# A change to a kernel

A Trainium2 kernel in raw Bass. Each change is traced through the code before it is run; then its result is given, and at the end why.

## The inputs

From the reference program:

~~~python
kernel_name = 'mk_metaformer_d1_conv_nchw1024_r2_1088f7'
~~~

The reference program's inputs, by name, type and shape:

~~~text
x: float32 [4, 512, 24, 24]
L0_conv_global_token: float32 [1, 1, 128]
L0_conv_in_proj_w: float32 [512, 128]
L0_conv_conv_w: float32 [256, 4]
L0_conv_conv_b: float32 [256]
L0_conv_x_proj_w: float32 [40, 256]
L0_conv_dt_proj_w: float32 [256, 8]
L0_conv_dt_proj_b: float32 [256]
L0_conv_A_log: float32 [256, 16]
L0_conv_D: float32 [256]
L0_conv_out_proj_w: float32 [128, 256]
L0_ffn_gate_w: float32 [8, 512]
L0_ffn_w1: float32 [8, 512, 1024]
L0_ffn_w2: float32 [8, 1024, 512]
L0_ffn_w3: float32 [8, 512, 1024]
L0_ffn_sw1: float32 [1, 512, 1024]
L0_ffn_sw2: float32 [1, 1024, 512]
L0_ffn_sw3: float32 [1, 512, 1024]
~~~

## The kernel

This version passes the check below. Parts that the changes do not touch are left out, as marked.

~~~python
import concourse.bass as bass
from concourse import mybir
from contextlib import ExitStack
def kernel_body(nc, x, token, in_w, conv_w, conv_b, xp_w, dtp_w, dtp_b,
                                     A_log, D_skip, out_w, gate_w, w1, w2, w3, sw1, sw2, sw3, out):
    fp32, bf16, i32 = mybir.dt.float32, mybir.dt.bfloat16, mybir.dt.int32
    ALU, ACT, AX = mybir.AluOpType, mybir.ActivationFunctionType, mybir.AxisListType
    ds = bass.ds
    P = 128
    B, C, H, W = x.shape
    R = 2
    RR = R * R
    PIX = H * W
    HALF = in_w.shape[0] // 2 // P
    NS = A_log.shape[1]
# ... lines 16 to 21 left out
    T = CP * RR
    NCH = B * JC
# ... lines 24 to 32 left out
    PH = 8
    WRING = 3
    BATCH = 3
# ... lines 36 to 46 left out
    NPH = NS // 2
# ... lines 48 to 57 left out
    with ctx:
        def sb(name, shape, dt=fp32):
            return ctx.enter_context(nc.sbuf_tensor(name, shape, dt))
        def sem(name):
            return ctx.enter_context(nc.semaphore(name))
# ... lines 63 to 112 left out
        yd = sb("yd", [P, HALF, T])
# ... lines 114 to 153 left out
        pair = [ctx.enter_context(nc.psum_tensor(f"pair{k}", [P, 2, 512], fp32)) for k in range(3)]
        single = [ctx.enter_context(nc.psum_tensor(f"single{k}", [P, 512], fp32)) for k in range(2)]
        bank = [pair[k // 2][:, k % 2, :] for k in range(6)] + [single[k][:, :] for k in range(2)]
        Yt, Dt = bank[0], pair[2]
# ... lines 158 to 172 left out
        e_w1 = [sem(f"e_piece_loaded{k}") for k in range(WRING)]
        e_w2 = [sem(f"e_batch_loaded{k}") for k in range(4)]
        e_ps = sem("e_piece_in_psum")
        e_h1, e_sil = sem("e_h1_copied"), sem("e_silu")
        e_act, e_y = sem("e_gated"), sem("e_y_added")
        f_mean, f_cen, f_sq, f_var, f_ln, f_rsq = (sem("f_" + n) for n in
                                                   "mean centred squared var ln rsqrt".split())
        f_st = sem("f_variance_copied")
        f_mc, b_mc = sem("f_mean_copied"), sem("b_mean_copied")
        f_y2 = sem("f_rsqrt_squared")
        f_nw = sem("f_newton_step")
        f_seq = sem("f_seq_written")
        f_hist = sem("f_hist_copied")
        f_ups, f_zps = sem("f_u_in_psum"), sem("f_z_in_psum")
        f_u, f_zc = sem("f_u_silu"), sem("f_z_copied")
        f_z = sem("f_z_silu")
        f_bcps, f_dtps = sem("f_bc_in_psum"), sem("f_dt_in_psum")
        f_hi, f_res, f_mid, f_lo = (sem("f_bc_" + n) for n in "hi residue mid lo".split())
        f_rank = sem("f_rank_copied")
        f_abs = sem("f_abs_relu")
        f_exp = sem("f_exp")
        f_ln1 = sem("f_ln1p")
        f_one, f_e1 = sem("f_one_plus"), sem("f_one_plus_less_1")
        f_dt1 = sem("f_dt_step")
        f_dt, f_dtu = sem("f_dt"), sem("f_dtu")
        m_B = sem("m_B_in_psum")
        m_dA = sem("m_dA")
        m_C = [sem("m_C_loaded" + str(r)) for r in range(2)]
        m_dts, m_dtus = sem("m_dt_stored"), sem("m_dtu_stored")
        m_dtR = [sem("m_dt_spread" + str(h)) for h in range(HALF)]
        m_dtuR = [sem("m_dtu_spread" + str(h)) for h in range(HALF)]
        f_cr, f_cst = sem("f_c_rows_copied"), sem("f_c_rows_stored")
        m_dBu0, m_dBu = sem("m_dBu_half0"), sem("m_dBu")
        m_h0, m_h = sem("m_h_half0_scanned"), sem("m_h_scanned")
# ... lines 207 to 212 stand in the diff
        b_st = sem("b_variance_copied")
        b_y2 = sem("b_rsqrt_squared")
        b_nw = sem("b_newton_step")
        b_xn = sem("b_normalised")
        b_tr, b_rows, b_lps, b_log = (sem("b_" + n) for n in
                                      "transposed rows_copied logits_in_psum logits".split())
        b_out = [sem("b_rows_stored0"), sem("b_rows_stored1")]
        r_ch = sem("routing_step")
        r_exp = sem("r_exp")
        r_ps = sem("r_counts_in_psum")
        r_cp = sem("r_counts_copied")
        r_done = sem("routed")
        r_place = sem("r_places_known")
        r_sc, r_tab, r_idx = sem("r_slots_scattered"), sem("r_slots_loaded"), sem("r_slot_tokens_cast")
        r_gix, r_aix = sem("r_gather_index"), sem("r_add_index")
        t_xps, t_xT = sem("t_x_transposed"), sem("t_xT_copied")
        t_h, t_silu, t_act = sem("t_h_in_psum"), sem("t_silu"), sem("t_act")
        t_aps, t_aT = sem("t_act_transposed"), sem("t_actT_copied")
        t_yps, t_y = sem("t_y_in_psum"), sem("t_y_copied")
        t_g = [sem("t_x_gathered0"), sem("t_x_gathered1")]
        t_add = [sem("t_y_added0"), sem("t_y_added1")]
        c_ld = [sem(f"c_sum_loaded{b}") for b in range(B)]
        c_ps, c_x = sem("c_transposed"), sem("c_added")
        c_out = sem("c_out_stored")
        u12 = u2[:, :, :].rearrange("p k t -> p (k t)")
        xin = [u12[:, k * C:(k + 1) * C] for k in range(2)]
        xT = [zz[:, k * C:(k + 1) * C].rearrange("p (r t) -> p r t", r=RR) for k in range(2)]
        sil = [XA[:, k * 512:(k + 1) * 512] for k in range(2)]
        act = [sp4[:, k * 512:(k + 1) * 512] for k in range(2)]
        actT = [sp4[:, (2 + k) * 512:(3 + k) * 512].rearrange("p (k t) -> p k t", k=4) for k in range(2)]
        yout = [sp4[:, (4 + k) * 512:(5 + k) * 512] for k in range(2)]
        ysum = [WALL[0:CP, b * JC * C:(b + 1) * JC * C].rearrange("p (j c) -> p j c", j=JC) for b in range(B)]
        rt = [WS0[0:CP, k * NCH * E:(k + 1) * NCH * E] for k in range(6)]
        cmp3 = WS0[0:CP, 1536:1536 + NCH * E * E]
# ... lines 247 to 266 left out
        def after(eng, s, count):
            if not (isinstance(count, int) and count <= 0):
                eng.wait_ge(s, count)
# ... lines 270 to 290 left out
        def _(sp):
# ... lines 292 to 338 left out
            def load_batch(n):
                first = BATCH * n % (3 * PH)
                sp.dma_start(wr2[:, n % 4, :, :, :].rearrange("p n k m -> p n (k m)"),
                             wsd[first:first + BATCH].rearrange("s p m -> p s m")).then_inc(e_w2[n % 4], 16)
# ... lines 343 to 367 left out
            def spread_dt(g, k, h):
                sp.wait_ge(m_dts, 16 * (HALF * g + h + 1))
                sp.sem_inc(s_sp_passed, 1)
                after(sp, m_dA, NS * (g - 1) + (h + 1) * NPH)
                spread_rows(dtR, k, 0, h, m_dtR[h])
            def spread_dtu(g, k, h):
                sp.wait_ge(m_dtus, 16 * (HALF * g + h + 1))
                sp.sem_inc(s_sp_passed, 1)
                after(sp, m_dBu, NS * (g - 1) + (h + 1) * NPH)
# ... lines 377 to 388 left out
            def batch(b, first, last):
                for j in range(JC):
                    g, k = b * JC + j, j % 2
                    front = not (last and j == JC - 1)
                    def weights(at):
                        for q in range(PH):
                            if FETCH_AT[j % GC][q] == at and not first and not (last and j == JC - 1 and q + WRING >= PH):
# ... lines 396 to 403 left out
                    if not (first and j < 3):
# ... lines 405 to 420 left out
                    if first and j < 4:
                        pieces_of_shared(j)
                    if first and 0 < j < 5:
                        zero_rows(5 * (j - 1), min(5 * j, TOK // P + 1))
                    if first and j == 4:
# ... lines 426 to 441 left out
            sp.wait_ge(m_y, NPH * NCH)
# ... lines 443 to 477 left out
        def _(pool):
# ... lines 479 to 509 left out
            def softplus_tail(n, g, k):
# ... lines 511 to 522 left out
                    pool.tensor_tensor(dt[:, h, :], dt[:, h, :], relx[:, h, :], ALU.add).then_inc(f_dt, 1)
                if n in (7, 8):
                    h = n - 7
                    if h == 0:
                        pool.wait_ge(f_dt, HALF * (g + 1))
                        pool.wait_ge(f_u, 2 * g + 2)
                    pool.tensor_tensor(dtu[:, h, :], dt[:, h, :], u[k][:, h, :], ALU.mult).then_inc(f_dtu, 1)
            def newton(g, stat, st_sem, y2_sem, nw_sem):
                pool.wait_ge(st_sem, g + 1)
                pool.wait_ge(y2_sem, g + 1)
                pool.tensor_tensor(stat[:, 3, :], stat[:, 3, :], stat[:, 0, :], ALU.mult).then_inc(nw_sem, 1)
                pool.wait_ge(nw_sem, 3 * g + 1)
                on_a_count()
                pool.tensor_scalar(stat[:, 3, :], stat[:, 3, :], -0.5, 1.5, ALU.mult, ALU.add).then_inc(nw_sem, 1)
                pool.wait_ge(nw_sem, 3 * g + 2)
                pool.tensor_tensor(stat[:, 3, :], stat[:, 3, :], stat[:, 2, :], ALU.mult).then_inc(nw_sem, 1)
            def history(g, k, start):
                after(pool, f_zps, 2 * (g - 1))
                if start:
                    on_a_count()
                    pool.tensor_copy(seq[k][:, 0:HIST], tokh[:, :]).then_inc(f_hist, 1)
                else:
                    pool.wait_ge(f_seq, g)
                    on_a_count()
                    pool.tensor_copy(seq[k][:, 0:HIST], seq[1 - k][:, T:T + HIST]).then_inc(f_hist, 1)
            def sequence(g, k):
                pool.wait_ge(f_nw, 3 * g + 3)
                after(pool, f_zps, 2 * (g - 1))
                pool.wait_ge(f_cen, g + 1)
                sview = seq[k][:, HIST:].rearrange("p (h a w e) -> p a e h w", h=HC, a=R, w=W)
                cview = cen.rearrange("p (a e) (h w) -> p a e h w", a=R, h=HC)
                rview = st[:, 3, :].rearrange("p (h w) -> p h w", h=HC).unsqueeze(1).to_broadcast([P, R, HC, W])
                for a in range(R):
                    done = pool.tensor_tensor(sview[:, a], cview[:, a], rview, ALU.mult)
                done.then_inc(f_seq, 1)
# ... lines 558 to 563 stand in the diff
                                   ALU.mult).then_inc(b_xn, 1)
            def centre(b, j, mean, mc_sem, copied, done, dst, free, count):
                pool.wait_ge(mc_sem, copied)
                after(pool, free, count)
                on_a_count()
                pool.tensor_tensor(dst, xchunk(b, j), mean[:, :].unsqueeze(1).to_broadcast([P, RR, CP]),
                                   ALU.subtract).then_inc(done, 1)
            def front_centre(g, b, j):
                centre(b, j, mcp, f_mc, g - 1, f_cen, cen, f_seq, g)
            def back_centre(g, b, j):
                pool.wait_ge(b_mc, g + 1)
                on_a_count()
                pool.tensor_tensor(xn(j), xchunk(b, j), mcp2[:, :].unsqueeze(1).to_broadcast([P, RR, CP]),
                                   ALU.subtract).then_inc(b_cen, 1)
            pool.wait_ge(s_in, 16 * 14)
            history(0, 0, True)
            newton(0, st, f_st, f_y2, f_nw)
            sequence(0, 0)
            history(1, 1, False)
            newton(1, st, f_st, f_y2, f_nw)
            sequence(1, 1)
            low_part(0, 0)
            front_centre(2, 0, 2)
            for n in range(NS):
                softplus_tail(n, 0, 0)
            def batch(b, first, last):
                for j in range(JC):
                    g, k = b * JC + j, j % 2
                    front = not (last and j == JC - 1)
# ... lines 593 to 598 stand in the diff
                        m = n % RING
                        pool.wait_ge(m_h, i + 1)
                        if n == 0:
                            pool.wait_ge(m_C[k], 16 * NQ * (b * (JC // 2) + j // 2 + 1))
                        after(pool, m_y, NPH * g + (n - RING) // 2 + 1)
                        pool.tensor_tensor(hC[m], hs[:, (NS * j + n) % HRING, :, :],
                                           Cs[k][:, n % NPH // 2, :].unsqueeze(1).to_broadcast([P, HALF, T]),
                                           ALU.mult).then_inc(m_hC, 1)
                        if front1 and n == 1:
                            newton(g + 2, st, f_st, f_y2, f_nw)
                        if front1 and n == 2:
                            history(g + 2, k, j == JC - 2)
# ... lines 611 to 616 stand in the diff
                            back_centre(g - 2, lb, lj)
                        if front0 and n == 10:
                            front_centre(g + 3, b if j < JC - 3 else b + 1, (j + 3) % JC)
                        if late and n == 14:
                            newton(g - 2, st2, b_st, b_y2, b_nw)
# ... lines 622 to 627 stand in the diff
            normalise(NCH - 2, JC - 2)
            back_centre(NCH - 1, B - 1, JC - 1)
            newton(NCH - 1, st2, b_st, b_y2, b_nw)
            normalise(NCH - 1, JC - 1)
            pool.wait_ge(r_place, 1)
            pool.wait_ge(s_slots, 16)
            for g in range(NCH):
                for s in range(2):
                    pool.indirect_dma_start(
                        out=slots, out_offset=bass.IndirectOffsetOnAxis(ap=dsti[:, s, g:g + 1], axis=0),
                        in_=pk[:, s, g, :], in_offset=None).then_inc(r_sc, 16)
            pool.wait_ge(r_sc, 16 * 2 * NCH)
            pool.dma_start(tab[:, :, :].rearrange("p t a -> p (t a)"), slots.rearrange("(p t) a -> p (t a)", p=P)).then_inc(r_tab, 16)
            pool.wait_ge(r_tab, 16)
            pool.tensor_copy(tabi[:, :], tab[:, :, 0]).then_inc(r_idx, 1)
            pool.wait_ge(r_idx, 1)
            pool.wait_ge(s_zero, 16 * 5)
            pool.wait_ge(m_du, HALF * NCH)
            pool.wait_ge(b_out[0], 16 * (NCH // 2))
            pool.wait_ge(b_out[1], 16 * (NCH // 2))
            def gather(t, k):
                if not (isinstance(t, int) and t < 2):
                    pool.wait_ge(t_xps, t - 1)
                on_a_count()
                pool.tensor_copy(gix[:, k:k + 1], tabi[:, ds(t, 1)]).then_inc(r_gix, 1)
                pool.wait_ge(r_gix, t + 1)
                on_a_count()
                pool.indirect_dma_start(out=xin[k], out_offset=None, in_=xrows,
                                        in_offset=bass.IndirectOffsetOnAxis(ap=gix[:, k:k + 1], axis=0)).then_inc(t_g[k], 16)
            def add_rows(t, k):
                after(pool, t_add[1 - k], (t + k) * 8)
                on_a_count()
                pool.tensor_copy(aix[:, k:k + 1], tabi[:, ds(t, 1)]).then_inc(r_aix, 1)
                pool.wait_ge(t_y, t + 1)
# ... lines 662 to 678 left out
        def _(sc):
# ... lines 680 to 692 left out
            def z_copy(g, r, h):
                sc.wait_ge(f_zps, 2 * g + h + 1)
                if h == 0:
                    after(sc, b_yd, 2 * (g - 1))
                nsc.activation(z[r][:, h, :], M1[:, 0:T], ACT.Copy).then_inc(f_zc, 1)
            def silu_z(g, r):
                sc.wait_ge(f_zc, 2 * g + 2)
                nsc.activation(z[r][:, :, :], z[r][:, :, :], ACT.Silu).then_inc(f_z, 1)
            def bc_hi(g, k):
                sc.wait_ge(f_bcps, g + 1)
                after(sc, m_B, NPH * (g - 1))
                after(sc, f_dtps, 2 * g)
                nsc.activation(dtr[:, :], M0[RK:RK + RANK, 0:T], ACT.Copy).then_inc(f_rank, 1)
                nsc.activation(S[k][:, :], M0[0:3 * BC, 0:T], ACT.Copy).then_inc(f_hi, 1)
                after(sc, f_cst, 16 * g)
                nsc.activation(bcrow[:, :], M0[0:BC, 0:T], ACT.Copy).then_inc(f_cr, 1)
            def bc_mid(g, k):
                sc.wait_ge(f_res, g + 1)
                nsc.activation(S[k][0:2 * BC, :], Rm[:, :], ACT.Copy).then_inc(f_mid, 1)
# ... lines 712 to 718 left out
            def exps(g):
                sc.wait_ge(f_abs, 2 * g + 2)
                after(sc, m_dts, 16 * HALF * g)
                after(sc, m_dtus, 16 * HALF * g)
                nsc.activation(expx[:, :, :], absx[:, :, :], ACT.Exp, scale=-1.0).then_inc(f_exp, 1)
                sc.wait_ge(f_exp, g + 1)
                nsc.activation(onex[:, :, :], expx[:, :, :], ACT.Identity, bias=1.0).then_inc(f_one, 1)
                nsc.preload_act_table_set("natural_log")
                nsc.activation(lnx[:, :, :], expx[:, :, :], ACT.Ln, bias=1.0).then_inc(f_ln1, 1)
                sc.wait_ge(f_one, g + 1)
                nsc.activation(onex[:, :, :], onex[:, :, :], ACT.Copy, bias=-1.0).then_inc(f_e1, 1)
                exp_and_ln()
            def square(g, cen_done, sq_done, src, dst, var_done):
                sc.wait_ge(cen_done, g + 1)
                after(sc, var_done, g)
                nsc.activation(dst, src, ACT.Square).then_inc(sq_done, 1)
            def rsqrt(g, stat, st_sem, ln_sem, rsq_sem, y2_sem, free, count):
                sc.wait_ge(st_sem, g + 1)
                nsc.activation(stat[:, 1, :], stat[:, 0, :], ACT.Ln).then_inc(ln_sem, 1)
                sc.wait_ge(ln_sem, g + 1)
                after(sc, free, count)
                nsc.activation(stat[:, 2, :], stat[:, 1, :], ACT.Exp, scale=-0.5).then_inc(rsq_sem, 1)
                sc.wait_ge(rsq_sem, g + 1)
                nsc.activation(stat[:, 3, :], stat[:, 2, :], ACT.Square).then_inc(y2_sem, 1)
            def front_rsqrt(g):
                rsqrt(g, st, f_st, f_ln, f_rsq, f_y2, f_seq, g)
            def back_rsqrt(g):
                rsqrt(g, st2, b_st, b_ln, b_rsq, b_y2, b_xn, g)
            def mean_copy(g, dst, ps, mean_sem, mc_sem, cen_sem):
                sc.wait_ge(mean_sem, g + 1)
                after(sc, cen_sem, g)
                nsc.activation(dst[:, :], ps, ACT.Copy).then_inc(mc_sem, 1)
            def out_copy(g, b, j):
                sc.wait_ge(b_ops, g + 1)
                ov = M0[:, 0:T].rearrange("p (h a w e) -> p a e h w", h=HC, a=R, w=W)
                for a in range(R):
# ... lines 755 to 760 stand in the diff
                nsc.activation(rows[:, :], ps[0:CP, :], ACT.Copy).then_inc(b_rows, 1)
            def logits(g, ps):
                sc.wait_ge(b_lps, g + 1)
                dst = Lg[:, g, :] if isinstance(g, int) else Lg[:, ds(g, 1), :].rearrange("p a e -> p (a e)")
                nsc.activation(dst, ps[0:CP, 0:E], ACT.Copy).then_inc(b_log, 1)
            def h1_copy(G, q, ps):
                sc.wait_ge(e_ps, 3 * PH * G + q + 1)
                nsc.activation(act8[:, q, :], ps, ACT.Copy).then_inc(e_h1, 1)
            def shared_silu(G):
                sc.wait_ge(e_h1, PH * (G + 1))
                nsc.activation(act8[:, :, :], act8[:, :, :], ACT.Silu).then_inc(e_sil, 1)
            def y_to_x(G, b, half, r, ps):
                sc.wait_ge(e_ps, 3 * PH * G + 2 * PH + 2 * r + 2)
                nsc.activation(xgroup(b, half, r), ps, ACT.Copy).then_inc(e_y, 1)
            def carry_pair(g, j, q):
                i = NS * g + 2 * q
                s = (NS * j + 2 * q) % HRING
                sc.wait_ge(m_h, i + 2)
                nsc.activation(carry[:, 2 * q:2 * q + 2, :], hs[:, s:s + 2, :, T - 1], ACT.Copy).then_inc(m_carry, 1)
            sc.wait_ge(s_setup, SETUP + 1)
            for h in range(HALF):
                nsc.activation(u[1][:, h, 0:1], M0[:, h:h + 1], ACT.Silu, bias=cb[:, h:h + 1])\
                   .then_inc(s_setup, 1)
            sc.wait_ge(s_setup, SETUP + 4)
            nsc.activation(S[1][:, 0:1], M0[0:3 * BC, 4:5], ACT.Copy)
            nsc.activation(dtr[:, 0:1], M0[RK:RK + RANK, 4:5], ACT.Copy).then_inc(s_setup, 1)
            sc.wait_ge(s_setup, SETUP + 6)
            nsc.activation(S[1][0:2 * BC, 0:1], Rm[:, 0:1], ACT.Copy).then_inc(s_setup, 1)
            sc.wait_ge(s_setup, SETUP + 9)
            for h in range(HALF):
                nsc.activation(absx[:, h, 0:1], M0[:, 12 + h:13 + h], ACT.Abs, bias=db[:, h:h + 1])
                nsc.activation(relx[:, h, 0:1], M0[:, 12 + h:13 + h], ACT.Relu, bias=db[:, h:h + 1])\
                   .then_inc(s_setup, 1)
            sc.wait_ge(s_setup, SETUP + 11)
# ... lines 795 to 813 left out
            def batch(b, first, last):
                for j in range(JC):
# ... lines 816 to 819 left out
                    late = not (first and j < 2)
                    behind = not (first and j == 0)
                    late3 = not (first and j < 3)
                    bb, bj = (b if j else b - 1), (j - 1) % JC
                    lj = (j - 2) % JC
                    for n in range(NS):
                        i = NS * g + n
                        h, q, c = n // NPH, n % NPH // 2, 2 * (n % 2)
                        if q == 0 and c == 0:
                            sc.wait_ge(m_dtR[h], 16 * NQ * (g + 1))
                        after(sc, m_h, i - AHEAD + 1)
                        for e in range(2):
                            a = nsc.activation(dA[(NS * j + n) % AHEAD][:, e, :], dtR[:, h * NQ + c + e, :], ACT.Exp,
                                               scale=AnR[:, c + e, h, q:q + 1])
                        a.then_inc(m_dA, 1)
                        if n % 2 == 0:
                            if n >= HRING:
                                carry_pair(g, j, (n - HRING) // 2)
                            elif not (first and j == 0):
                                carry_pair(g - 1, (j - 1) % JC, (n + NS - HRING) // 2)
                        if front1 and n == 1:
                            square(g + 2, f_cen, f_sq, cen, sq, f_var)
                        if not first:
                            G, phase = group_of(b, j), j % GC
                            for q in range(PH):
                                if phase == H1_OUT[q] // NS and n == H1_OUT[q] % NS:
                                    h1_copy(G, q, E1)
                        if n == 2:
                            if front:
                                silu_u(g + 1, 1 - k)
                            silu_z(g, k)
                            if not first and j % GC == 1:
                                shared_silu(group_of(b, j))
                            exp_and_ln()
                        if front and n == 4:
                            bc_hi(g + 1, 1 - k)
                        if front and n == 5:
# ... lines 857 to 862 stand in the diff
                            abs_relu(g + 1, 0)
                            exps(g + 1)
                        if front and n == 8:
                            bc_mid(g + 1, 1 - k)
                        if front and n == 12:
                            z_copy(g + 1, (j + 1) % 2, 0)
                        if front and n == 14:
                            z_copy(g + 1, (j + 1) % 2, 1)
                        if n == 10:
                            if late:
                                sc.wait_ge(b_mean, g - 1)
                            if late3:
                                logits(g - 3, M1)
                            if late:
                                mean_copy(g - 2, mcp2, M1[:, STAT:STAT + CP], b_mean, b_mc, b_cen)
                        if late and n == 14:
                            square(g - 2, b_cen, b_sq, xn(lj), sq2, b_var)
                        if n == 11:
                            if behind:
                                out_copy(g - 1, bb, bj)
                            if front0:
                                mean_copy(g + 3, mcp, M0[:, STAT:STAT + CP], f_mean, f_mc, f_cen)
                        if late3 and n == 3:
                            back_rsqrt(g - 3)
# ... lines 887 to 892 stand in the diff
            h1_copy(L0, 0, EE[0])
            out_copy(NCH - 1, B - 1, JC - 1)
            square(NCH - 2, b_cen, b_sq, xn(JC - 2), sq2, b_var)
            h1_copy(L0, 1, EE[1])
            mean_copy(NCH - 1, mcp2, M0[:, STAT:STAT + CP], b_mean, b_mc, b_cen)
            back_rsqrt(NCH - 2)
            rows_copy(NCH - 3, 1, bank[4])
            h1_copy(L0, 2, EE[0])
            square(NCH - 1, b_cen, b_sq, xn(JC - 1), sq2, b_var)
            h1_copy(L0, 3, EE[1])
            h1_copy(L0, 4, EE[0])
            back_rsqrt(NCH - 1)
            h1_copy(L0, 5, EE[1])
            rows_copy(NCH - 2, 0, bank[5])
            logits(NCH - 2, bank[0])
            h1_copy(L0, 6, EE[0])
            h1_copy(L0, 7, EE[1])
            logits(NCH - 1, M0)
            rows_copy(NCH - 1, 1, bank[4])
            sc.wait_ge(r_ch, 2)
            nsc.activation(rt[1], rt[0], ACT.Exp).then_inc(r_exp, 1)
            shared_silu(L0)
            for r in range(RR):
                y_to_x(L0, B - 1, 0, r, EE[r % 2])
            for q in range(PH):
                h1_copy(L1, q, EE[q % 2])
            shared_silu(L1)
            for r in range(RR):
                y_to_x(L1, B - 1, 1, r, EE[r % 2])
            def xT_copy(t, k):
                sc.wait_ge(t_xps, t + 1)
                nsc.activation(xT[k].rearrange("p r t -> p (r t)"), bank[4][:, :], ACT.Copy).then_inc(t_xT, 1)
            def silu(t, q):
                sc.wait_ge(t_h, 2 * t + q + 1)
# ... lines 927 to 929 left out
            def y_copy(t, k):
# ... lines 931 to 933 left out
                nsc.activation(yout[k], bank[7][:, :], ACT.Copy).then_inc(t_y, 1)
            def tile(t, k, behind=True, ahead=True):
# ... lines 936 to 939 left out
                if behind:
                    y_copy(t - 1, 1 - k)
            sc.wait_ge(b_yd, 2 * NCH)
            sc.wait_ge(m_dtus, 16 * HALF * NCH)
            xT_copy(0, 0)
            tile(0, 0, behind=False)
# ... lines 946 to 954 left out
        def _(v):
            nv = nc.vector
            v.wait_ge(s_setup, 1)
            nv.tensor_scalar(An[:, :, :], An[:, :, :], -1.0, None, ALU.mult).then_inc(s_setup, 1)
            for h in range(HALF):
                for tap in range(TAPS):
                    last = nv.tensor_scalar(wsc[h][:, tap, :], in_raw[:, h, :], cw[:, h, tap:tap + 1], None, ALU.mult)
# ... lines 962 to 964 left out
            for h in range(HALF):
                dg = nv.tensor_scalar(Dg[:, h, :], ident[:, :], Dk[:, h:h + 1], None, ALU.mult)
# ... lines 967 to 981 left out
            v.wait_ge(s_setup, SETUP + 13)
            nv.scalar_tensor_tensor(out=onex[:, :, 0], in0=onex[:, :, 0], scalar=-1.0, in1=expx[:, :, 0],
                                    op0=ALU.add, op1=ALU.subtract).then_inc(s_setup, 1)
            v.wait_ge(s_setup, SETUP + 14)
            nv.tensor_tensor(lnx[:, :, 0], lnx[:, :, 0], onex[:, :, 0], ALU.subtract).then_inc(s_setup, 1)
            v.wait_ge(s_setup, SETUP + 15)
            nv.tensor_tensor(lnx[:, :, 0], lnx[:, :, 0], relx[:, :, 0], ALU.add).then_inc(s_setup, 1)
            v.wait_ge(s_setup, SETUP + 16)
            nv.tensor_tensor(lnx[:, :, 0], lnx[:, :, 0], u[1][:, :, 0], ALU.mult).then_inc(s_setup, 1)
            v.wait_ge(s_setup, SETUP + 18)
            nv.tensor_copy(du0[:, :, :].rearrange("p c h -> p (c h)"), M0[:, 32:32 + NQ * HALF]).then_inc(s_setup, 1)
            v.wait_ge(s_setup, SETUP + 19)
            h0v = h0[:, :, :].rearrange("p (h q s) e -> p h q s e", h=HALF, q=NQ)
            for h in range(HALF):
                for c in range(NQ):
                    last = nv.tensor_scalar(h0v[:, h, :, c // 2, c % 2], M0[:, 16:16 + NQ], du0[:, c, h:h + 1], None, ALU.mult)
            last.then_inc(s_setup, 1)
            def variance(g, stat, var_sem, st_sem, nw_sem, ps, eps):
                v.wait_ge(var_sem, g + 1)
                after(v, nw_sem, 3 * g)
                nv.tensor_scalar(stat[:, 0, :], ps, eps, None, ALU.add).then_inc(st_sem, 1)
            def front_variance(g, ps):
                variance(g, st, f_var, f_st, f_nw, ps, EPS_C)
            def back_variance(g, ps):
                variance(g, st2, b_var, b_st, b_nw, ps, EPS_T)
            def centre(g, b, j, mean_sem, done, dst, ps, free, count):
                v.wait_ge(mean_sem, g + 1)
                after(v, free, count)
                nv.tensor_tensor(dst, xchunk(b, j), ps.unsqueeze(1).to_broadcast([P, RR, CP]),
                                 ALU.subtract).then_inc(done, 1)
            def residue(g, k):
                v.wait_ge(f_hi, g + 1)
                v.wait_ge(f_cr, g + 1)
                v.wait_ge(f_rank, g + 1)
# ... lines 1016 to 1026 stand in the diff
                nv.tensor_tensor(act8[:, q, :], act8[:, q, :], ps, ALU.mult).then_inc(e_act, 1)
            v.wait_ge(s_setup, TOKEN_DONE)
            v.wait_ge(s_x0, 16)
            for g in range(2):
                centre(g, 0, g, f_mean, f_cen, cen, bank[g][:, 0:CP], f_seq, g)
                front_variance(g, bank[2 + g][:, 0:CP])
            v.wait_ge(s_w2, 16)
            for r in range(RR):
                last = nv.tensor_copy(w2p[:, r * IK * P:(r + 1) * IK * P].rearrange("p (k m) -> p k m", k=IK),
                                      hs_all[:, 0:IK * C].rearrange("p (k m r) -> p r k m", k=IK, r=RR)[:, r, :, :])
            last.then_inc(s_w2p, 1)
            residue(0, 0)
            v.wait_ge(s_x, 16 * (B - 1))
            def batch(b, first, last):
                for j in range(JC):
                    g, k = b * JC + j, j % 2
                    front = not (last and j == JC - 1)
                    front1 = not (last and j >= JC - 2)
                    front0 = not (last and j >= JC - 3)
                    late = not (first and j < 2)
                    behind = not (first and j == 0)
                    bb, bj = (b if j else b - 1), (j - 1) % JC
                    for n in range(NS):
                        i = NS * g + n
                        m = (NS * j + n) % HRING
                        h, ph, c = n // NPH, n // 2, 2 * (n % 2)
                        Bq = Bb[ph % 2]
                        stat = Bq[:, STAT:STAT + CP]
                        if n % 2 == 0:
                            v.wait_ge(m_B, NPH * g + ph + 1)
                        if front1 and n == 0:
                            front_variance(g + 2, stat)
                        if late and n == 14:
                            back_variance(g - 2, stat)
                        if n % NPH == 0:
                            v.wait_ge(m_dtuR[h], 16 * NQ * (g + 1))
                        dBu = (Dt[:, 0, 0:T], Dt[:, 1, 0:T])
                        after(v, m_h0, i)
                        nv.tensor_tensor(dBu[0], dtuR[:, h * NQ + c, :], Bq[:, 0:T], ALU.mult).then_inc(m_dBu0, 1)
                        after(v, m_h, i)
# ... lines 1067 to 1076 stand in the diff
                            r = Y_OUT.index(n)
                            v.wait_ge(e_ps, 3 * PH * group_of(b, j) + 2 * PH + 2 * r + 2)
                            xv = xgroup(b - 1, j // GC, r)
                            nv.tensor_tensor(xv, xv, E1, ALU.add).then_inc(e_y, 1)
                        v.wait_ge(m_dA, i + 1)
                        after(v, m_hC, i - HRING + 1)
                        after(v, m_carry, NPAIR * g + (n - HRING) // 2 + 1)
                        for e in range(2):
                            init = (h0 if j == 0 else carry)[:, n, e:e + 1]
                            v.wait_ge((m_dBu0, m_dBu)[e], i + 1)
                            scan = nv.tensor_tensor_scan(hs[:, m, e, :], dA[(NS * j + n) % AHEAD][:, e, :],
# ... lines 1088 to 1094 stand in the diff
            def link(ins):
                step[0] += 1
                ins.then_inc(r_ch, 1)
                v.wait_ge(r_ch, step[0])
            Lv = Lg[:, :, :]
            ge, eg = "p (g e) -> p g e", "p (e g) -> p e g"
            q0, q1, q2, q3, q4, q5 = rt
            def g3(t):
                return t.rearrange(ge, e=E)
            def wide(t):
                return t.unsqueeze(2).to_broadcast([CP, NCH, E])
            mx = small[:, 0, 0:NCH]
            c4 = cmp3.rearrange("p (g e f) -> p g e f", e=E, f=E)
            q4i = smalli2[:, :]
            til, end, base, one8 = (small[:, a, 0:E] for a in range(1, 5))
            def softmax_and_greater():
                v.wait_ge(b_log, NCH)
                link(nv.reduce_max(mx, Lv, AX.X))
                link(nv.tensor_tensor(g3(q0), Lv, wide(mx), ALU.subtract))
                v.wait_ge(r_exp, 1)
                link(nv.reduce_sum(mx, g3(q1), AX.X))
                link(nv.reciprocal(mx, mx))
                link(nv.tensor_tensor(g3(q1), g3(q1), wide(mx), ALU.mult))
                for e in range(E):
                    s_e = g3(q1)[:, :, e:e + 1].to_broadcast([CP, NCH, E])
                    link(nv.tensor_tensor(c4[:, :, e, :], g3(q1), s_e, ALU.is_gt))
                    if e % 2 == 1 and e > 3:
                        shared_gate(LGRP, e // 2 - 2, EE[e // 2 % 2])
                link(nv.reduce_sum(g3(q2), c4, AX.X))
            def choose():
                for e in range(E):
                    s_e = g3(q1)[:, :, e:e + 1].to_broadcast([CP, NCH, E])
                    link(nv.tensor_tensor(c4[:, :, e, :], g3(q1), s_e, ALU.is_equal))
                    link(nv.tensor_tensor(c4[:, :, e, :], c4[:, :, e, :],
                                          low[:, e, :].unsqueeze(1).to_broadcast([CP, NCH, E]), ALU.mult))
# ... lines 1130 to 1134 left out
            def weights_of_the_two():
                for s in range(2):
                    link(nv.tensor_scalar(q4, q2, float(s), None, ALU.is_equal))
                    link(nv.tensor_tensor(q4, q4, q1, ALU.mult))
# ... lines 1139 to 1142 left out
                for s in range(2):
                    link(nv.tensor_tensor(pk[:, s, :, 1], pk[:, s, :, 1], mx, ALU.mult))
# ... lines 1145 to 1150 left out
            def places():
                link(nv.memset(q4, 1.0))
                link(nv.memset(q4.rearrange(eg, e=E)[:, :, 0:1], 0.0))
                link(nv.tensor_tensor_scan(q5, q4, q0, 0.0, ALU.mult, ALU.add))
# ... lines 1155 to 1159 left out
                link(nv.tensor_tensor_scan(end, one8, til, 0.0, ALU.mult, ALU.add))
                link(nv.tensor_tensor(base, end, til, ALU.subtract))
                link(nv.tensor_scalar(base, base, float(P), None, ALU.mult))
# ... lines 1163 to 1167 left out
                for s in range(2):
                    link(nv.tensor_scalar(q4, q2, float(s), None, ALU.is_equal))
                    link(nv.tensor_tensor(q4, q4, q0, ALU.mult))
# ... lines 1171 to 1173 left out
                    link(nv.tensor_scalar(mx, mx, float(RTT), None, ALU.mult))
                    link(nv.scalar_tensor_tensor(out=dsti[:, s, :], in0=q4i, scalar=-float(P * RTT - 1), in1=mx,
                                                 op0=ALU.mult, op1=ALU.add))
                nv.memset(small[:, 7, :], 0.0).then_inc(r_place, 1)
                link(nv.tensor_scalar(endt[:, :], end[0:1, :], 1.0, None, ALU.add))
            def tables():
# ... lines 1180 to 1186 left out
                link(nv.tensor_scalar(twait[:, :], tset[:, :], 48.0, None, ALU.mult))
                link(nv.tensor_scalar(toff[:, :], tset[:, :], 1, None, ALU.bitwise_and))
                link(nv.tensor_scalar(toff[:, :], toff[:, :], float(SETW), None, ALU.mult))
                nv.memset(small[:, 7, 0:1], 0.0).then_inc(t_yps, 1)
                nv.memset(small[:, 7, 1:2], 0.0).then_inc(r_done, 1)
            def gate(t, q):
# ... lines 1193 to 1195 left out
                nv.scalar_tensor_tensor(out=act[q], in0=sil[q], scalar=tab[:, ds(t, 1), 1], in1=bank[2 + q][:, :],
                                        op0=ALU.mult, op1=ALU.mult).then_inc(t_act, 1)
# ... lines 1198 to 1226 left out
        def _(pe):
# ... lines 1228 to 1310 left out
            def out_product(g, b, j):
                pe.wait_ge(b_yd, 2 * (g + 1))
                after(pe, b_x, g)
                ov = M0[:, 0:T].rearrange("p (h a w e) -> p a h w e", h=HC, a=R, w=W)
                for h in range(HALF):
                    mm(M0[:, 0:T], Wo[:, h, :], yd[:, h, :], start=(h == 0), stop=False)
# ... lines 1317 to 1319 left out
                last.then_inc(b_ops, 1)
# ... lines 1321 to 1384 left out
                        pe.wait_ge(e_act, PH * G + q - 1)
                    up_piece(w, half, EE[q % 2])
                else:
                    if q == 0:
                        pe.wait_ge(e_act, PH * G + 7)
                    elif q == 1:
                        pe.wait_ge(e_act, PH * G + 8)
                    elif q % 2 == 0 and q > 2:
                        pe.wait_ge(e_y, RR * G + q // 2 - 1)
                    down_piece(w, half, q, EE[q // 2 % 2], B - 1)
            pe.wait_ge(s_setup, TOKEN_DONE)
            pe.wait_ge(s_x0, 16)
            for g in range(2):
                mean_of(xchunk(0, g), f_mean, bank[g][:, 0:CP])
            mean_of(xchunk(0, 2), f_mean, bank[4][:, 0:CP])
            for g in range(2):
                pe.wait_ge(f_sq, g + 1)
                mean_of(sq, f_var, bank[2 + g][:, 0:CP])
                if g == 0:
                    for two in range(2):
                        u_first(0, 0, two)
                    for two in range(2):
                        u_second(0, 0, two)
            projections(0, 0)
            dt_product(0, 1)
            dt_product(0, 0)
            z_first(0, 0)
            z_second(0, 0)
            for two in range(2):
                u_first(1, 1, two)
            for two in range(2):
                u_second(1, 1, two)
            def spread(g, j, p):
                mm(Bb[p % 2][:, 0:T], sel[:, p % NQ, :], S[j % 2][:, :], start=True, stop=True).then_inc(m_B, 1)
# ... lines 1419 to 1425 stand in the diff
                    last = mm(Yt[c * DS:(c + 1) * DS, 0:T], fold[:, :], hC[(n - 1 + c // 2) % RING][:, c % 2, :],
                              start=False, stop=(q == NQ - 1), tile_position=(0, c * DS))
                last.then_inc(m_y, 1)
            pe.wait_ge(f_st, 2)
            pe.wait_ge(f_sq, 3)
            mean_of(sq, f_var, Bb[0][:, STAT:STAT + CP])
            pe.wait_ge(s_x, 16 * (B - 1))
            pe.wait_ge(f_lo, 1)
            for p in range(2):
                spread(0, 0, p)
            projections(1, 1)
            def batch(b, first, last):
                for j in range(JC):
                    g, k = b * JC + j, j % 2
                    front = not (last and j == JC - 1)
                    front1 = not (last and j >= JC - 2)
                    front0 = not (last and j >= JC - 3)
                    late = not (first and j < 2)
                    behind = not (first and j == 0)
                    late3 = not (first and j < 3)
                    lb, lj = (b if j >= 2 else b - 1), (j - 2) % JC
                    bb, bj = (b if j else b - 1), (j - 1) % JC
                    for n in range(NS):
                        ph = n // 2
                        stat = Bb[ph % 2][:, STAT:STAT + CP]
                        pe.wait_ge(m_dBu, NS * g + n + 1)
                        if late and n == 11:
                            pe.wait_ge(b_sq, g - 1)
                            mean_of(sq2, b_var, stat)
                        if n % 2 == 1:
                            if ph < NPH - 2:
                                spread(g, j, ph + 2)
                            elif front:
                                if ph == NPH - 2:
                                    pe.wait_ge(f_lo, g + 2)
                                spread(g + 1, j + 1, ph + 2 - NPH)
                            if n >= 3:
                                add_pair(g, k, n - 2)
                            elif behind:
# ... lines 1465 to 1495 left out
                        if n == 5 and behind:
# ... lines 1497 to 1504 left out
                        for q in range(PH):
                            if not first and PIECE_AT[j % GC][q] == n:
                                piece(group_of(b, j), b - 1, j // GC, j % GC, q)
                        for q in range(PH):
                            if PIECE_AT[(j + 1) % GC][q] == n - NS:
                                if j == JC - 1 and not last:
                                    piece(group_of(b + 1, 0), b, 0, 0, q)
                                elif j < JC - 1 and not first:
# ... lines 1513 to 1591 left out
            def tile(t, k, behind=True, ahead=True):
# ... lines 1593 to 1595 left out
                if behind:
# ... lines 1597 to 1615 left out
            tile(0, 0, behind=False)
# ... lines 1617 to 1653 left out
~~~

## The check

Each version is built for the chip and then run in the instruction-level simulator with its race detector on. The run must end, and the outputs must be finite and agree with the reference within bounds. A version can fail by a data race, a semaphore race, a deadlock, NaN or inf, wrong values, a read of memory that it has not written, or a refusal by the build. The simulator fills memory that was never written with NaN and refuses most reads of bytes that still belong to an earlier tile.

## Change 1, to the kernel above

~~~diff
--- before.py
+++ after.py
@@ -207,6 +207,7 @@
         m_hC, m_carry = sem("m_hC"), sem("m_carry_pair_copied")
         m_du = sem("m_D_u_added")
         m_y = sem("m_y_added")
+        b_yc = sem("b_y_copied")
         b_yd, b_ops, b_x = (sem("b_" + n) for n in "gated out_in_psum residual".split())
         b_mean, b_cen, b_sq, b_var, b_ln, b_rsq = (sem("b_" + n) for n in
                                                    "mean centred squared var ln rsqrt".split())
@@ -558,6 +559,10 @@
             def low_part(g, k):
                 pool.wait_ge(f_mid, g + 1)
                 pool.tensor_tensor(S[k][0:BC, :], Rm[0:BC, :], S[k][0:BC, :], ALU.subtract).then_inc(f_lo, 1)
+            def gate_y(g, k, h):
+                pool.wait_ge(b_yc, HALF * g + h + 1)
+                pool.wait_ge(f_z, g + 1)
+                pool.tensor_tensor(yd[:, h, :], yd[:, h, :], z[k][:, h, :], ALU.mult).then_inc(b_yd, 1)
             def normalise(g, j):
                 pool.wait_ge(b_nw, 3 * g + 3)
                 pool.tensor_tensor(xn(j), xn(j), st2[:, 3, :].unsqueeze(1).to_broadcast([P, RR, CP]),
@@ -593,6 +598,7 @@
                     front1 = not (last and j >= JC - 2)
                     front0 = not (last and j >= JC - 3)
                     late = not (first and j < 2)
+                    behind = not (first and j == 0)
                     lb, lj = (b if j >= 2 else b - 1), (j - 2) % JC
                     for n in range(NS):
                         i = NS * g + n
@@ -611,6 +617,10 @@
                             sequence(g + 2, k)
                         if front and n == 9:
                             low_part(g + 1, 1 - k)
+                        if n == 11:
+                            gate_y(g, k, 0)
+                        if behind and n == 3:
+                            gate_y(g - 1, 1 - k, 1)
                         if front:
                             softplus_tail(n, g + 1, 1 - k)
                         if late and n == 6:
@@ -622,6 +632,7 @@
                         if late and n == 15:
                             normalise(g - 2, lj)
             batches(pool, batch)
+            gate_y(NCH - 1, 1, 1)
             pool.wait_ge(m_h, NS * NCH)
             back_centre(NCH - 2, B - 1, JC - 2)
             newton(NCH - 2, st2, b_st, b_y2, b_nw)
@@ -755,6 +766,10 @@
                     xv = X[:, ds(b * RR + a * R, R), j * CP:(j + 1) * CP].rearrange("p e (h w) -> p e h w", h=HC)
                     done = nsc.activation(xv, ov[:, a], ACT.Copy)
                 done.then_inc(b_x, 1)
+            def y_half_copy(g, h):
+                sc.wait_ge(m_y, NPH * g + (h + 1) * (NPH // 2))
+                after(sc, b_ops, g)
+                nsc.activation(yd[:, h, :], Yt[:, 0:T], ACT.Copy).then_inc(b_yc, 1)
             def rows_copy(g, k, ps):
                 sc.wait_ge(b_tr, g + 1)
                 after(sc, b_out[1 - k], (g + k) * 8)
@@ -857,6 +872,10 @@
                             abs_relu(g + 1, 1)
                         if front1 and n == 6:
                             front_rsqrt(g + 2)
+                        if behind and n == 7:
+                            y_half_copy(g - 1, 1)
+                        if n == 15:
+                            y_half_copy(g, 0)
                         if late3 and n == 7:
                             rows_copy(g - 3, 1 - k, M1)
                         if front and n == 7:
@@ -887,6 +906,7 @@
             batches(sc, batch)
             L0, L1 = LGRP, LGRP + 1
             back_rsqrt(NCH - 3)
+            y_half_copy(NCH - 1, 1)
             sc.wait_ge(b_mean, NCH - 1)
             logits(NCH - 3, bank[5])
             mean_copy(NCH - 2, mcp2, bank[5][:, STAT:STAT + CP], b_mean, b_mc, b_cen)
@@ -1016,11 +1036,6 @@
                 after(v, f_mid, g)
                 after(v, f_lo, g)
                 nv.tensor_tensor(Rm[:, :], M0[0:2 * BC, 0:T], S[k][0:2 * BC, :], ALU.subtract).then_inc(f_res, 1)
-            def gate_y(g, r, h):
-                v.wait_ge(m_y, NPH * g + (h + 1) * (NPH // 2))
-                v.wait_ge(f_z, g + 1)
-                after(v, b_ops, g)
-                nv.tensor_tensor(yd[:, h, :], Yt[:, 0:T], z[r][:, h, :], ALU.mult).then_inc(b_yd, 1)
             def shared_gate(G, q, ps):
                 v.wait_ge(e_sil, G + 1)
                 v.wait_ge(e_ps, 3 * PH * G + PH + q + 1)
@@ -1067,10 +1082,6 @@
                         nv.tensor_tensor(dBu[1], dtuR[:, h * NQ + c + 1, :], Bq[:, 0:T], ALU.mult).then_inc(m_dBu, 1)
                         if front and n == 1:
                             residue(g + 1, 1 - k)
-                        if behind and n == 3:
-                            gate_y(g - 1, 1 - k, 1)
-                        if n == 11:
-                            gate_y(g, k, 0)
                         if not first and j % GC == 1 and n in GATED_AT:
                             shared_gate(group_of(b, j), GATED_AT.index(n), E1)
                         if not first and j % GC == 2 and n in Y_OUT:
@@ -1088,7 +1099,6 @@
                                                          dBu[e], init, ALU.mult, ALU.add)
                             scan.then_inc((m_h0, m_h)[e], 1)
             batches(v, batch)
-            gate_y(NCH - 1, 1, 1)
             back_variance(NCH - 2, M1[:, 0:CP])
             back_variance(NCH - 1, bank[2][:, 0:CP])
             step = [0]
@@ -1419,7 +1429,7 @@
             def add_pair(g, k, n):
                 h, q = n // NPH, n % NPH // 2
                 if q == 0:
-                    after(pe, b_yd, HALF * g + h)
+                    after(pe, b_yc, HALF * g + h)
                     mm(Yt[:, 0:T], Dg[:, h, :], u[k][:, h, :], start=True, stop=False).then_inc(m_du, 1)
                 pe.wait_ge(m_hC, NS * g + n + 1)
                 for c in range(NQ):
~~~

### Trace

1. The hunks in order.
- New semaphore `b_yc`.
- Pool gains `gate_y`: it waits on `b_yc` and `f_z`, multiplies `yd[:, h, :]` by `z[k][:, h, :]` in place and increments `b_yd`.
- Pool gains a `behind` flag.
- Pool calls `gate_y(g, k, 0)` at n=11 and `gate_y(g-1, 1-k, 1)` at n=3.
- Pool calls `gate_y(NCH-1, 1, 1)` after the batches.
- ScalarE gains `y_half_copy`: it waits on `m_y` and `b_ops`, copies `Yt` (bank 0) to `yd` and increments `b_yc`.
- ScalarE calls it at n=7 for (g-1, 1), at n=15 for (g, 0), and in the tail.
- VectorE loses `gate_y` and its three calls.
- PE `add_pair` waits on `b_yc` instead of `b_yd` before restarting `Yt`.

2. Operands. `yd` is made by `sb("yd", [P, HALF, T])`, so it is fp32 SBUF. Pool reads `yd` and `z`; the latter is written by ScalarE in `z_copy` and lies in SBUF, since the tail views `zz` as `xT`. The Trainium skill's PSUM page says GpSimd cannot touch PSUM, and Pool now touches none here. ScalarE may read PSUM. No new buffer appears. Legal.

3. Counts. The loop `front and n == 14` and `NPH = NS // 2` fit NS=16 and NPH=8, with HALF=2 and four pairs per half. `add_pair` increments `m_y` once per pair. For g=0, h=0 the copy waits for `m_y` 4 and makes `b_yc` 1. For h=1 it waits for 8 and makes 2. For g=5 the waits are 44 and 48, giving `b_yc` 11 and 12. The last chunk ends at 2*NCH. Pool waits for 2g+h+1, matching exactly. ScalarE alone increments `b_yc`, in the order (g,0), (g,1), and Pool alone increments `b_yd`. No second source can meet either wait.

4. Could PE overwrite `Yt` during the copy? Half 1 of g opens at n=9 of `add_pair` with `after(pe, b_yc, HALF * g + h)`, here 2g+1, which is the copy of half 0. Half 0 of g+1 waits for 2g+2. The copy starts only when `m_y` holds all four pairs, and PE cannot open the next half before it ends. In the loop bank 0 has one reader and one writer, ordered both ways. VectorE works in `Dt`, which is another bank pair.

5. Could ScalarE overwrite `yd` before its last product is read? `after(sc, b_ops, g)` before writing chunk g requires `out_product(g-1)`, which itself did `pe.wait_ge(b_yd, 2 * (g + 1))` for its own g. So both Pool gates of g-1 and PE's reads precede the copy. PE reads chunk g only after `b_yd` reaches 2g+2, which follows the copies through `b_yc`. Ordered.

6. Does `z` survive until the Pool gate? `z_copy(g+1, ...)` at n=12 does `after(sc, b_yd, 2 * (g - 1))` with its own g, that is 2g: both gates of g-1, the earlier user of that buffer. Half 1 at n=14 follows on the same queue. The gate waits `f_z` g+1, set by `silu_z(g, k)` at n=2 of chunk g. The moved reader is still covered.

7. Can the new waits form a cycle? At n=3 PE's `add_pair(g, k, 1)` waits for `b_yc` 2g, which comes from ScalarE at n=7. ScalarE needs `m_h` at 16g+8-AHEAD. AHEAD is not printed. VectorE at n=1 runs `residue(g+1)`, which needs `f_hi` from ScalarE's n=4 while `m_h` is 16g+1. The old code passes, so 4-AHEAD+1 <= 1 and AHEAD >= 4. For n=7 the scan of n=3 at most is needed. VectorE has `m_B` for ph 0 and 1 already and does not need PE's n=3 pair. `m_y` 8g comes from PE's n=1. This part closes.

8. At n=11 PE issues `spread(g, j, 7)` before `add_pair(g, k, 9)`, which waits for ScalarE n=15. That needs `m_h` 16g+12 at most, the scan of n=11. VectorE has the spreads it needs, and its `m_hC` need is 16g+12-HRING. Pool reaches hC of n=11 before it waits on `b_yc`; even if RING held it earlier on `m_y`, ScalarE's copy wants only `m_y` 8g+4, already given at PE n=9. ScalarE's `square(g-2, b_cen...)` at n=14 needs Pool n=6, and `mean_copy(g+3)` needs a centre from the previous chunk. These close.

9. Does ScalarE need PE work placed after those blocked pairs? `z_copy(g+1, ..., 1)` at n=14 needs `f_zps`, `abs_relu(g+1, 1)` needs dt, and `h1_copy` needs `e_ps`. The PE positions of these (lines 1465 to 1504, and the table PIECE_AT) are left out. With AHEAD at least 4, ScalarE n=7 and n=15 can be issued when VectorE has done n=3 and n=11, the same points as the old gates. The printed lines show no cycle; the hidden placement stays the one risk.

10. Pool at n=3 waits for ScalarE n=7. It already waits at n=1 for `f_y2` from `front_rsqrt(g+2)` at ScalarE n=6. `exps(g+1)` on ScalarE comes after the copy and needs nothing from the Pool gate. `out_copy(g-1)` at ScalarE n=11 needs `b_ops`, hence Pool's n=3 gate, hence ScalarE n=7, which is earlier. No loop.

11. Removed VectorE waits: `m_y`, `f_z`, `b_ops`. VectorE's remaining writes go to `hs` (guarded by `m_hC`, `m_carry`), `Dt` (`m_h0`, `m_h`), `Rm` (`f_mid`, `f_lo`), and X through `e_ps`, whose pieces follow PE's own chain. None of the printed accesses leans on the dropped waits.

12. Tail. `back_rsqrt(NCH-3)` precedes the last copy, and Pool's last `newton`/`normalise` in the loop needs exactly that, then comes its gate. The copy waits `m_y` 8*NCH. ScalarE's later `xT` writes over `zz` follow `sc.wait_ge(b_yd, 2 * NCH)`. The late reuse of bank 0 for logits follows `normalise(NCH-2)`, queued on Pool behind the final gate, whose `b_yc` wait covers the read. PE's tail order is left out.

13. Weighing: no fault is found in counts, buffers or engines. The riskiest new access is ScalarE's write of `yd`, closed by `after(sc, b_ops, g)`. The leftover danger is a deadlock through unprinted PE positions. The forecast is a pass with the same products as before.

Verdict before the run: it passes the check (chance of passing: 83 in 100).

### Result

The version passed the check. It also gave the right result on a Trainium2 chip.

## Why change 1 passed

A near version deadlocked:

~~~text
DeadlockException: Deadlock detected!
simulate(): machine quiescent with 22 timeline(s) still parked — deadlock:
  Core 0: PE waits for PL, PL waits for ACT, ACT waits for PE.
  The program has branches, so an instruction said to be still to come may never run.
  Core 0: PE is stuck at I-16285 (Matmult, kernel.py:1436): m_hC (Sem174) is 383 and must be >= 384. PL I-4158 (TensorTensor, kernel.py:610) would add 1, but comes 5 instructions after I-4150, where PL is stuck.
[cut]
~~~

From that version to this one:

~~~diff
--- before.py
+++ after.py
@@ -906,6 +906,6 @@
             batches(sc, batch)
             L0, L1 = LGRP, LGRP + 1
+            back_rsqrt(NCH - 3)
             y_half_copy(NCH - 1, 1)
-            back_rsqrt(NCH - 3)
             sc.wait_ge(b_mean, NCH - 1)
             logits(NCH - 3, bank[5])
~~~

The most fragile place is the tail of ScalarE. `y_half_copy(NCH - 1, 1)` waits for `m_y` at NPH * NCH, so it needs PE's last `add_pair`. That pair waits for `m_hC` at NS * NCH. The message prints 384, and 384 / 16 gives NCH = 24.

Pool makes increment 384 with the hC product of n=15 in the last chunk. One trip earlier, at n=14, it calls `newton(g - 2, st2, b_st, b_y2, b_nw)`. With g = 23 that waits for `b_y2` at 22. In the loop ScalarE reaches only `back_rsqrt(g - 3)`, chunk 20, so 22 comes from the tail call `back_rsqrt(NCH - 3)`.

In this version that call is issued before the copy. It needs `b_st` from VectorE's `back_variance(g - 2, stat)` at n=14 and `b_xn` at 21 from the previous chunk, and neither needs the last `m_y`.

The near version differs only in swapping the two calls. ScalarE then parks on `m_y`, Pool on ScalarE, and PE on `m_hC` 383. The message does not print Pool's wait, but between increments 383 and 384 of `m_hC` the printed Pool code has only one wait on a ScalarE semaphore, the `b_y2` wait of that `newton`.

The rule comes from the code: each engine's stream issues its waits in order, and a wait placed ahead of the increment it indirectly needs never ends.

The trace in hindsight. Step 12 decided it: "`back_rsqrt(NCH-3)` precedes the last copy, and Pool's last `newton`/`normalise` in the loop needs exactly that". It did not walk the cycle that the reverse order gives, through `m_hC` and `m_y`, but it named the line.

Step 11's list of VectorE's remaining writes is incomplete: of those in the loop it leaves out `act8`, written in `shared_gate` behind `e_sil` and `e_ps`, and `st` and `st2`, written in `variance` behind the Newton semaphores. None of these used the dropped waits. Steps 7 to 9 rested on unprinted AHEAD, piece tables and PE positions, step 12 on PE's tail, and step 2 inferred where `z` lies from `zz`. The simulator pass settles the deadlock doubt of step 9 for the checker; the chip's right result is a separate run.

To carry over. When work moves to another engine and its last instance lands after the loop, check which increments that engine's tail still owes to the final loop trips, and that the new wait stands behind them.
